# A change to a kernel

A Trainium2 kernel in raw Bass. Each change is traced through the code before it is run; then its result is given, and at the end why.

## The reference

~~~python
import numpy as np
import jax
import jax.numpy as jnp
def _softmax(x, axis=-1):
    return jax.nn.softmax(x, axis=axis)
def _gelu(x):
    return jax.nn.gelu(x, approximate=True)
def _silu(x):
    return jax.nn.silu(x)
def _sigmoid(x):
    return jax.nn.sigmoid(x)
def _layernorm(x, axis=-1, eps=1e-05):
    m = jnp.mean(x, axis=axis, keepdims=True)
    v = jnp.var(x, axis=axis, keepdims=True)
    return (x - m) / jnp.sqrt(v + eps)
def _scatter_add(tgt, idx, src, axis=0):
    return tgt.at[idx].add(src)
def _segment_sum(src, seg, n):
    return jax.ops.segment_sum(src, seg, n)
kernel_name = 'mk_rec_standalone_d1_rec_r8_b4fa67'
def setup_inputs(seed: int=0):
    np.random.seed(seed)
    _w = jnp.asarray
    def _rec_inputs():
        import jax
        import jax.numpy as jnp
        _rk = jax.random.key(seed)
        r_x = -9.29491e-05 + 1.00016 * jax.random.normal(jax.random.fold_in(_rk, 1), (2048, 39, 64), jnp.float32)
        return r_x
    r_x = _rec_inputs()
    def _L0_rec_setup():
        import jax, jax.numpy as jnp
        import numpy as np
        key = jax.random.key(seed)
        ks = jax.random.split(key, 4)
        B, F, D, A = (256, 39, 64, 64)
        x = jax.random.normal(ks[0], (B, F, D), dtype=jnp.float32)
        W_w = jax.random.normal(ks[1], (D, A), dtype=jnp.float32) * (1.0 / np.sqrt(D))
        b_w = jnp.zeros((A,), dtype=jnp.float32)
        W_h = jax.random.normal(ks[2], (A,), dtype=jnp.float32) * (1.0 / np.sqrt(A))
        b_h = jnp.zeros((1,), dtype=jnp.float32)
        W_p = jax.random.normal(ks[3], (D, 1), dtype=jnp.float32) * (1.0 / np.sqrt(D))
        b_p = jnp.zeros((1,), dtype=jnp.float32)
        return {'x': x, 'W_w': W_w, 'b_w': b_w, 'W_h': W_h, 'b_h': b_h, 'W_p': W_p, 'b_p': b_p}
    _L0_rec_all = _L0_rec_setup()
    _L0_rec_in = {k: v for k, v in _L0_rec_all.items() if k in ('W_w', 'b_w', 'W_h', 'b_h', 'W_p', 'b_p')}
    del _L0_rec_all
    return {'r_x': r_x, 'L0_rec_W_w': _L0_rec_in['W_w'], 'L0_rec_b_w': _L0_rec_in['b_w'], 'L0_rec_W_h': _L0_rec_in['W_h'], 'L0_rec_b_h': _L0_rec_in['b_h'], 'L0_rec_W_p': _L0_rec_in['W_p'], 'L0_rec_b_p': _L0_rec_in['b_p']}
def reference(r_x, L0_rec_W_w, L0_rec_b_w, L0_rec_W_h, L0_rec_b_h, L0_rec_W_p, L0_rec_b_p):
    import jax
    import jax.numpy as jnp
    def _L0_rec_ref(x, W_w, b_w, W_h, b_h, W_p, b_p):
        import jax, jax.numpy as jnp
        import numpy as np
        B, F, D = x.shape
        row, col = np.triu_indices(F, k=1)
        ip = x[:, row, :] * x[:, col, :]
        hidden = jax.nn.relu(jnp.einsum('bpd,da->bpa', ip, W_w) + b_w)
        logits = jnp.einsum('bpa,a->bp', hidden, W_h) + b_h[0]
        a = jax.nn.softmax(logits, axis=1)[:, :, None]
        pooled = jnp.sum(a * ip, axis=1)
        return pooled @ W_p + b_p
    y = _L0_rec_ref(r_x, L0_rec_W_w, L0_rec_b_w, L0_rec_W_h, L0_rec_b_h, L0_rec_W_p, L0_rec_b_p)
    return y
_drawn_inputs = setup_inputs
def setup_inputs(seed=0):
    import zlib
    import numpy as np
    out = dict(_drawn_inputs(seed))
    spreads = {'L0_rec_b_w': (0.0, 0.1)}
    factors = {}
    for name, (base, spread) in spreads.items():
        noise = np.random.default_rng([zlib.crc32(name.encode()), seed]).standard_normal(out[name].shape)
        drawn = base * np.exp(spread * noise) if base else spread * noise
        out[name] = jnp.asarray(drawn.astype(out[name].dtype))
    for name, factor in factors.items():
        out[name] = (out[name] * factor).astype(out[name].dtype)
    return out
~~~

## The kernel

This version passes the check below. Lines that stand in the diff are not repeated here, as marked.

~~~python
import concourse.bass as bass
from concourse import mybir
from contextlib import ExitStack
def bass_pairwise_attention_pooling(
    nc: bass.Bass,
    x: bass.AP,
    w_hidden: bass.AP,
    b_hidden: bass.AP,
    w_logit: bass.AP,
    b_logit: bass.AP,
    w_out: bass.AP,
    b_out: bass.AP,
# ... lines 13 to 19 stand in the diff
    BATCHES, FIELDS, D = x.shape
    A = w_hidden.shape[1]
    P = 2 * D
    assert P == 128 and A == D and FIELDS % 2 == 1
    HALF = BATCHES // 2
    OFFSETS = FIELDS // 2
# ... lines 26 to 51 stand in the diff
            return ctx.enter_context(nc.sbuf_tensor(name, shape, dt))
        def ps(name, shape):
            return ctx.enter_context(nc.psum_tensor(name, shape, fp32))
        def sem(name):
# ... lines 56 to 95 stand in the diff
        exps_ready = sem("exps_ready")
        pooled_ready = sem("pooled_ready")
# ... lines 98 to 104 stand in the diff
            def load(unit, slot):
# ... lines 106 to 132 stand in the diff
                    at = 32 * q + 16 * h
                    sp.dma_start(y_dram[q, h, :, :], y_all[at:at + GROUP_STEPS, :],
                                 allow_slow_non_contiguous=True).then_inc(y_stored, 16)
            sp.wait_ge(y_stored, 16 * 2 * QUADS)
        @block.gpsimd
        def _(pool):
            nc.gpsimd.memset(ident[:, :], 0.0).then_inc(ident_ready, 1)
            pool.wait_ge(ident_ready, 1)
            nc.gpsimd.affine_select(out=ident[:, :], in_=ident[:, :], compare_op=ALU.not_equal, fill=1.0,
# ... lines 142 to 283 stand in the diff
                        last = nc.tensor.matmul(z[col:col + A, q % 2, b, 0:cols.stop - cols.start],
                                                w_tiles[row:row + D, col:col + A],
# ... lines 286 to 359 stand in the diff
    import numpy as _np
    import concourse.bacc as _bacc
    from concourse import mybir as _mybir
    from concourse.bass_utils import run_bass_kernel_spmd as _run
    nc = _bacc.Bacc("TRN2", target_bir_lowering=False, num_devices=1)
    arrays, args = {}, []
    for name in _INS:
        a = _np.ascontiguousarray(inputs[name])
        arrays[f"in_{name}_dram"] = a
        args.append(nc.dram_tensor(f"in_{name}_dram", a.shape, _mybir.dt.from_np(a.dtype), kind="ExternalInput").ap())
    for i, (shape, dtype) in enumerate(_OUTS):
        dt = _mybir.dt.from_np(_np.dtype(dtype))
        args.append(nc.dram_tensor(f"out_{i}_dram", shape, dt, kind="ExternalOutput").ap())
    bass_pairwise_attention_pooling(nc, *args)
    r = _run(nc, [arrays], core_ids=[0])
    return r.results[0]["out_0_dram"]
~~~

## The check

Each version is built for the chip and then run in the instruction-level simulator with its race detector on. The run must end, and the outputs must be finite and agree with the reference within bounds. A version can fail by a data race, a semaphore race, a deadlock, NaN or inf, wrong values, a read of memory that it has not written, or a refusal by the build. The simulator fills memory that was never written with NaN and refuses most reads of bytes that still belong to an earlier tile. The race detector takes semaphore waits and drains, with what follows from them, as order. Queue order serves between TensorE's matmuls and transposes, except in the row-tile case below; on another engine it does not order a compute instruction's write after an earlier compute instruction's read, whatever the distance. It also counts as data races, when nothing orders them, two engines on one PSUM bank and 32-partition quadrant, reads included; two matmuls from different row tiles of one tiling mode into one bank and quadrant; and two Pool instructions in which different Q7 cores both read or both write the same 16 partitions, the cores being counted from each operand's start partition. A wait on an engine's compute instruction covers its earlier compute instructions. Most reads of SBUF or PSUM bytes last written under another tensor's name are refused, padding included.

## Change 1, to the kernel above

~~~diff
--- before.py
+++ after.py
@@ -13,7 +13,6 @@
     y: bass.AP,
 ):
     fp32 = mybir.dt.float32
-    bf16 = mybir.dt.bfloat16
     ALU = mybir.AluOpType
     ACT = mybir.ActivationFunctionType
     AX = mybir.AxisListType
@@ -26,26 +25,30 @@
     PAIRS = FIELDS * OFFSETS
     WIDE = FIELDS + OFFSETS
     QUADS = 4
-    BODY = 4
+    STEPS = HALF // QUADS
     GROUP_STEPS = P // 2 // QUADS
-    GROUP_BODIES = GROUP_STEPS // BODY
-    GROUPS = HALF // (GROUP_STEPS * QUADS)
-    BODIES = GROUPS * GROUP_BODIES
+    GROUPS = STEPS // GROUP_STEPS
+    GROUP_UNITS = GROUP_STEPS // 2
+    UNITS = STEPS // 2
     UNIT_DUOS = 2 * QUADS
-    UNITS = HALF // UNIT_DUOS
     CHUNKS = UNIT_DUOS // 2
     ROWS = 2 * FIELDS
-    HALF_DUOS = UNIT_DUOS // 2
+    AHEAD = 4
+    SLOTS = 4
+    assert GROUP_UNITS % SLOTS == 0 and GROUP_STEPS % AHEAD == 0
     BANK = 512
     HCOLS = (PAIRS + 1) // 2
     PARTS = (slice(0, HCOLS), slice(HCOLS, PAIRS))
-    ZCOLS = HCOLS + HCOLS % 2
     LOWEST = -3.0e38
-    LOGIT, VALUE, KINDS = (0, 1), 2, 3
-    XCOLS = slice(ZCOLS, ZCOLS + ROWS)
-    assert ZCOLS + ROWS <= BANK
+    XCOLS = slice(0, 2 * ROWS)
+    GCOLS = slice(2 * ROWS, 2 * ROWS + UNIT_DUOS // 2 * WIDE)
+    GROWS = D + FIELDS
+    assert GCOLS.stop <= BANK
     x_rows_dram = x.rearrange("(h c r) f d -> h (r f) c d", h=2, r=2)
     y_dram = y.rearrange("(h g t q) o -> q h t (g o)", h=2, g=GROUPS, q=QUADS)
+    gram = nc.dram_tensor("gram", [BATCHES, FIELDS, WIDE], fp32, kind="Internal").ap()
+    gram_units = gram.rearrange("(h n p j) i w -> h j i n p w", h=2, n=UNITS, j=2)
+    gram_rows = gram.rearrange("(h t q) i w -> h q t (i w)", h=2, q=QUADS)
     ctx = ExitStack()
     with ctx:
         def sb(name, shape, dt=fp32):
@@ -56,40 +59,46 @@
             return ctx.enter_context(nc.semaphore(name))
         w_tiles = sb("w_tiles", [P, P])
         b_col = sb("b_col", [P, 1])
-        head_cols = sb("head_cols", [P, KINDS, 32 + GROUP_STEPS - 1])
-        head_w = sb("head_w", [P, KINDS, BODY, 32])
+        wh_col = sb("wh_col", [P, 1])
+        wp_col = sb("wp_col", [P, 1])
         bh_col = sb("bh_col", [P, 1])
         bp_col = sb("bp_col", [P, 1])
+        head_w = sb("head_w", [P, GROUP_STEPS, 2, 32])
         ident = sb("ident", [ROWS, ROWS])
-        ones_row = sb("ones_row", [1, P], bf16)
-        zero_row = sb("zero_row", [1, HCOLS], bf16)
-        last_row = sb("last_row", [1, HCOLS], bf16)
-        x_rows = sb("x_rows", [ROWS, 2, CHUNKS, 2 * D])
-        x_wide = sb("x_wide", [P, 2, UNIT_DUOS, WIDE])
-        prod = sb("prod", [P, BODY, QUADS, PAIRS])
+        x_rows = sb("x_rows", [ROWS, SLOTS, CHUNKS, 2 * D])
+        x_wide = sb("x_wide", [P, SLOTS, UNIT_DUOS, WIDE])
+        x_scaled = sb("x_scaled", [P, 2, UNIT_DUOS, FIELDS])
+        prod = sb("prod", [P, AHEAD, QUADS, PAIRS])
         hidden = sb("hidden", [P, 2, QUADS, 2, HCOLS])
+        gram_out = sb("gram_out", [P, 2, 2, CHUNKS, WIDE])
+        values = sb("values", [P, 2, 2 * HCOLS])
         neg_max = sb("neg_max", [P, 1])
         exp_bias = sb("exp_bias", [P, 1])
         exps = sb("exps", [P, 2, HCOLS])
-        weighted = sb("weighted", [P, 2, HCOLS])
+        weighted = sb("weighted", [P, 2 * HCOLS])
         exp_sum = sb("exp_sum", [P, 1])
         pooled = sb("pooled", [P, 1])
         inv_sum = sb("inv_sum", [P, 1])
         y_all = sb("y_all", [P, GROUPS])
         z = ps("z", [P, 2, 2, BANK])
-        heads = ps("heads", [P, 2, 2, BANK])
+        logits = ps("logits", [P, 2, BANK])
+        cross = ps("cross", [P, 2, BANK])
         zeroed = sem("zeroed")
         params = sem("params")
+        head_w_ready = sem("head_w_ready")
         ident_ready = sem("ident_ready")
-        x_loaded = [sem("x_loaded0"), sem("x_loaded1")]
+        x_loaded = [sem(f"x_loaded{i}") for i in range(SLOTS)]
         x_transposed = sem("x_transposed")
         x_spread = sem("x_spread")
+        x_scaled_ready = sem("x_scaled_ready")
+        gram_ready = sem("gram_ready")
+        gram_copied = sem("gram_copied")
+        gram_written = [sem(f"gram_written{i}") for i in range(2)]
+        values_loaded = [sem(f"values_loaded{i}") for i in range(2)]
         prod_ready = sem("prod_ready")
         z_claimed = sem("z_claimed")
         z_ready = sem("z_ready")
         hidden_ready = sem("hidden_ready")
-        head_w_ready = sem("head_w_ready")
-        values_done = sem("values_done")
         logits_done = sem("logits_done")
         max_ready = sem("max_ready")
         bias_ready = sem("bias_ready")
@@ -98,7 +107,9 @@
         inv_ready = sem("inv_ready")
         y_ready = sem("y_ready")
         y_stored = sem("y_stored")
-        N_PARAMS = 14
+        N_PARAMS = 12
+        GRAM_DMAS = 4
+        VALUE_DMAS = 2 * QUADS
         block = ctx.enter_context(nc.Block())
         @block.sync
         def _(sp):
@@ -106,27 +117,54 @@
                 for h in range(2):
                     sp.dma_start(x_rows[:, slot, :, h * D:(h + 1) * D],
                                  x_rows_dram[h, :, bass.ds(unit * CHUNKS, CHUNKS), :]).then_inc(x_loaded[slot], 16)
-            load(0, 0)
-            load(1, 1)
-            sp.wait_ge(zeroed, 1)
-            for h in range(2):
-                rows = slice(h * D, (h + 1) * D)
-                for c in range(2):
-                    sp.dma_start(w_tiles[rows, c * A:(c + 1) * A], w_hidden).then_inc(params, 16)
-                sp.dma_start(b_col[rows, :], b_hidden.rearrange("(a o) -> a o", o=1)).then_inc(params, 16)
-                for b, kind in enumerate(LOGIT):
-                    at = GROUP_STEPS - 1 + GROUP_STEPS * (h ^ b)
-                    sp.dma_start(head_cols[rows, kind, at:at + 1],
-                                 w_logit.rearrange("(a o) -> a o", o=1)).then_inc(params, 16)
-                at = GROUP_STEPS - 1 + GROUP_STEPS * h
-                sp.dma_start(head_cols[rows, VALUE, at:at + 1], w_out).then_inc(params, 16)
-            for col, scalar in ((bh_col, b_logit), (bp_col, b_out)):
-                sp.dma_start(col[:, :],
-                             scalar.rearrange("(a o) -> a o", o=1).broadcast_to((P, 1))).then_inc(params, 16)
-            with sp.Fori(1, UNITS // 2) as u:
-                for slot in range(2):
-                    sp.wait_ge(x_transposed, 2 * u + slot - 1)
-                    load(2 * u + slot, slot)
+            def write_gram(unit, slot):
+                sp.wait_ge(gram_copied, unit + 1)
+                for j in range(2):
+                    for h in range(2):
+                        at = (h ^ j) * D
+                        sp.dma_start(gram_units[h, j, :, bass.ds(unit, 1), :, :],
+                                     gram_out[at:at + FIELDS, slot, j, :, :]).then_inc(gram_written[slot], 16)
+            def load_values(g, slot):
+                for written in gram_written:
+                    sp.wait_ge(written, 16 * GRAM_DMAS * (GROUP_UNITS // 2) * (g + 1))
+                for q in range(QUADS):
+                    for h in range(2):
+                        at = 32 * q + GROUP_STEPS * h
+                        first = gram_rows[h, q, bass.ds(GROUP_STEPS * g, GROUP_STEPS), 1:2]
+                        bands = bass.AP(first.tensor, first.offset,
+                                        [first.ap[0], [WIDE + 1, FIELDS], [1, OFFSETS]])
+                        sp.dma_start(values[at:at + GROUP_STEPS, slot, 0:PAIRS].rearrange(
+                            "p (i k) -> p i k", k=OFFSETS), bands).then_inc(values_loaded[slot], 16)
+            for unit in range(SLOTS):
+                load(unit, unit)
+                if unit == 0:
+                    for h in range(2):
+                        rows = slice(h * D, (h + 1) * D)
+                        for c in range(2):
+                            sp.dma_start(w_tiles[rows, c * A:(c + 1) * A], w_hidden).then_inc(params, 16)
+                        for col, vector in ((b_col, b_hidden.rearrange("(a o) -> a o", o=1)),
+                                            (wh_col, w_logit.rearrange("(a o) -> a o", o=1)), (wp_col, w_out)):
+                            sp.dma_start(col[rows, :], vector).then_inc(params, 16)
+                    for col, scalar in ((bh_col, b_logit), (bp_col, b_out)):
+                        sp.dma_start(col[:, :],
+                                     scalar.rearrange("(a o) -> a o", o=1).broadcast_to((P, 1))).then_inc(params, 16)
+            def group(g, pairs, last=False):
+                for m in range(GROUP_UNITS):
+                    unit = GROUP_UNITS * g + m
+                    if not (last and m >= GROUP_UNITS - SLOTS):
+                        sp.wait_ge(x_transposed, unit + 1)
+                        load(unit + SLOTS, m % SLOTS)
+                    if m == GROUP_UNITS - 1 and not (isinstance(g, int) and g < 2):
+                        sp.wait_ge(pooled_ready, g - 1)
+                    write_gram(unit, m % 2)
+                load_values(g, pairs)
+            group(0, 0)
+            group(1, 1)
+            with sp.Fori(1, GROUPS // 2 - 1) as k:
+                group(2 * k, 0)
+                group(2 * k + 1, 1)
+            group(GROUPS - 2, 0)
+            group(GROUPS - 1, 1, last=True)
             sp.wait_ge(y_ready, GROUPS)
             for q in range(QUADS):
                 for h in range(2):
@@ -142,142 +180,162 @@
                                     base=0, pattern=[[-1, ROWS]], channel_multiplier=1).then_inc(ident_ready, 1)
         @block.vector
         def _(dve):
-            nc.vector.memset(ones_row[:, :], 1.0)
-            nc.vector.memset(zero_row[:, :], 0.0)
-            nc.vector.memset(last_row[:, 0:HCOLS - 1], 0.0)
-            nc.vector.memset(last_row[:, HCOLS - 1:HCOLS], LOWEST)
-            nc.vector.memset(z[:, :, 1, PAIRS - HCOLS:ZCOLS], 0.0)
-            nc.vector.memset(head_cols[:, :, :], 0.0).then_inc(zeroed, 1)
-            def multiply(step, e):
-                slot, duo = e // 2, QUADS * (e % 2)
-                x0 = x_wide[:, slot, duo:duo + QUADS, 0:FIELDS]
-                one = bass.AP(x0.tensor, x0.offset, [x0.ap[0], x0.ap[1], [0, OFFSETS], x0.ap[2]])
-                x1 = x_wide[:, slot, duo:duo + QUADS, 1:1 + FIELDS]
-                other = bass.AP(x1.tensor, x1.offset, [x1.ap[0], x1.ap[1], [1, OFFSETS], x1.ap[2]])
-                dve.wait_ge(x_spread, 2 * (step - e) + 4 * (e // 2) + 4)
-                if not (isinstance(step, int) and step < BODY):
-                    dve.wait_ge(values_done, step - BODY + 1)
+            nc.vector.memset(cross[:, :, :], 0.0)
+            nc.vector.memset(z[:, :, 1, PAIRS - HCOLS:HCOLS], 0.0)
+            nc.vector.memset(logits[:, 1, PAIRS - HCOLS:HCOLS], LOWEST)
+            nc.vector.memset(values[:, :, PAIRS:2 * HCOLS], 0.0)
+            nc.vector.memset(head_w[:, :, :, :], 0.0).then_inc(zeroed, 1)
+            def spread(unit, slot):
+                dve.wait_ge(x_transposed, unit + 1)
+                x_cols = cross[:, :, XCOLS].rearrange("p j (r f) -> p j r f", f=FIELDS)
+                wide = x_wide[:, slot, :, :].rearrange("p (j r) f -> p j r f", j=2)
+                nc.vector.tensor_copy(wide[:, :, :, 0:FIELDS], x_cols).then_inc(x_spread, 1)
+                nc.vector.tensor_copy(wide[:, :, :, FIELDS:WIDE], x_cols[:, :, :, 0:OFFSETS]).then_inc(x_spread, 1)
+            def multiply(step, unit, slot, half):
+                x0 = x_wide[:, slot, QUADS * half:QUADS * (half + 1), 0:FIELDS]
+                one = bass.AP(x0.tensor, x0.offset, [x0.ap[0], x0.ap[1], x0.ap[2], [0, OFFSETS]])
+                x1 = x_wide[:, slot, QUADS * half:QUADS * (half + 1), 1:1 + FIELDS]
+                other = bass.AP(x1.tensor, x1.offset, [x1.ap[0], x1.ap[1], x1.ap[2], [1, OFFSETS]])
+                if half == 0:
+                    dve.wait_ge(x_spread, 2 * (unit + 1))
+                if not (isinstance(step, int) and step < AHEAD):
+                    dve.wait_ge(z_ready, QUADS * (step - AHEAD + 1))
                 nc.vector.tensor_tensor(
-                    prod[:, e, :, :].rearrange("p q (k i) -> p q k i", k=OFFSETS), one, other,
+                    prod[:, (2 * slot + half) % AHEAD, :, :].rearrange("p q (i k) -> p q i k", k=OFFSETS), one, other,
                     ALU.mult).then_inc(prod_ready, 1)
-            def pool_group(g):
-                dve.wait_ge(values_done, GROUP_STEPS * (g + 1))
+            def copy_gram(unit, slot, earlier):
+                dve.wait_ge(gram_ready, unit + 1)
+                if not (isinstance(earlier, int) and earlier == 0):
+                    dve.wait_ge(gram_written[slot], 16 * GRAM_DMAS * earlier)
+                nc.vector.tensor_copy(gram_out[0:GROWS, slot, :, :, :],
+                                      cross[0:GROWS, :, GCOLS].rearrange("p j (d w) -> p j d w", w=WIDE)
+                                      ).then_inc(gram_copied, 1)
+            def find_max(g):
                 dve.wait_ge(logits_done, GROUP_STEPS * (g + 1))
-                nc.vector.tensor_reduce(neg_max[:, :], heads[:, 0, :, 0:HCOLS], AX.XY, ALU.max,
+                nc.vector.tensor_reduce(neg_max[:, :], logits[:, :, 0:HCOLS], AX.XY, ALU.max,
                                         negate=True).then_inc(max_ready, 1)
                 dve.wait_ge(max_ready, g + 1)
                 nc.vector.tensor_scalar(exp_bias[:, :], neg_max[:, :], bh_col[:, 0:1], bh_col[:, 0:1],
                                         ALU.subtract, ALU.add).then_inc(bias_ready, 1)
+            def pool_group(g, slot, loads):
                 dve.wait_ge(exps_ready, g + 1)
-                nc.vector.tensor_tensor_reduce(out=weighted[:, :, :], in0=exps[:, :, :],
-                                               in1=heads[:, 1, :, 0:HCOLS], scale=1.0, scalar=0.0,
+                dve.wait_ge(values_loaded[slot], 16 * VALUE_DMAS * loads)
+                nc.vector.tensor_tensor_reduce(out=weighted[:, :], in0=exps[:, :, :].rearrange("p b n -> p (b n)"),
+                                               in1=values[:, slot, :], scale=1.0, scalar=0.0,
                                                op0=ALU.mult, op1=ALU.add, accum_out=pooled[:, :]).then_inc(pooled_ready, 1)
                 nc.vector.reciprocal(inv_sum[:, :], exp_sum[:, :]).then_inc(inv_ready, 1)
                 dve.wait_ge(pooled_ready, g + 1)
                 dve.wait_ge(inv_ready, g + 1)
                 nc.vector.tensor_scalar(y_all[:, bass.ds(g, 1)], pooled[:, :], inv_sum[:, 0:1], bp_col[:, 0:1],
                                         ALU.mult, ALU.add).then_inc(y_ready, 1)
-            def body(v):
-                for e in range(BODY):
-                    multiply(BODY * v + e, e)
-            body(0)
-            body(1)
-            with dve.Fori(2, GROUP_BODIES + 1) as v:
-                body(v)
-            pool_group(0)
-            with dve.Fori(1, GROUPS - 1) as g:
-                with dve.Fori(1, GROUP_BODIES + 1) as w:
-                    body(GROUP_BODIES * g + w)
-                pool_group(g)
-            with dve.Fori(BODIES - GROUP_BODIES + 1, BODIES) as v:
-                body(v)
-            pool_group(GROUPS - 1)
+            def unit_work(unit, slot, earlier, ended=None, parity=0, loads=0):
+                spread(unit, slot)
+                if ended is not None:
+                    find_max(ended)
+                multiply(2 * unit, unit, slot, 0)
+                if not (isinstance(unit, int) and unit < 2):
+                    copy_gram(unit - 2, slot % 2, earlier)
+                if ended is not None:
+                    pool_group(ended, parity, loads)
+                multiply(2 * unit + 1, unit, slot, 1)
+            spread(0, 0)
+            multiply(0, 0, 0, 0)
+            dve.wait_ge(params, 16 * N_PARAMS)
+            for h in range(2):
+                for b in range(2):
+                    first = head_w[h * D:(h + 1) * D, 0, b, GROUP_STEPS * (h ^ b):GROUP_STEPS * (h ^ b) + 1]
+                    spots = bass.AP(first.tensor, first.offset, [first.ap[0], [2 * 32 + 1, GROUP_STEPS], [1, 1]])
+                    w = wh_col[h * D:(h + 1) * D, 0:1]
+                    nc.vector.tensor_copy(spots, bass.AP(w.tensor, w.offset, [w.ap[0], [0, GROUP_STEPS], [1, 1]])
+                                          ).then_inc(head_w_ready, 1)
+            spread(1, 1)
+            multiply(1, 0, 0, 1)
+            multiply(2, 1, 1, 0)
+            multiply(3, 1, 1, 1)
+            unit_work(2, 2, 0)
+            def group(g, parity, loads):
+                for m in range(3, GROUP_UNITS + 3):
+                    unit, earlier = GROUP_UNITS * g + m, GROUP_UNITS // 2 * g + (m - 2) // 2
+                    if m == GROUP_UNITS + 2:
+                        unit_work(unit, m % SLOTS, earlier, ended=g, parity=parity, loads=loads)
+                    else:
+                        unit_work(unit, m % SLOTS, earlier)
+            group(0, 0, 1)
+            with dve.Fori(0, (GROUPS - 2) // 2) as k:
+                group(2 * k + 1, 1, k + 1)
+                group(2 * k + 2, 0, k + 2)
+            for unit in range(UNITS - GROUP_UNITS + 3, UNITS):
+                unit_work(unit, unit % SLOTS, unit // 2 - 1)
+            for unit in (UNITS - 2, UNITS - 1):
+                copy_gram(unit, unit % 2, unit // 2)
+            find_max(GROUPS - 1)
+            pool_group(GROUPS - 1, 1, GROUPS // 2)
         @block.scalar
         def _(act):
-            def spread(unit, slot, half):
-                x_cols = z[:, half, :, XCOLS].rearrange("p b (r f) -> p b r f", f=FIELDS)
-                duos = slice(half * HALF_DUOS, (half + 1) * HALF_DUOS)
-                wide = x_wide[:, slot, duos, :].rearrange("p (b r) f -> p b r f", b=2)
-                if not (isinstance(unit, int) and unit < 2):
-                    act.wait_ge(prod_ready, 2 * unit - 2)
-                nc.scalar.copy(wide[:, :, :, 0:FIELDS], x_cols).then_inc(x_spread, 1)
-                nc.scalar.copy(wide[:, :, :, FIELDS:WIDE], x_cols[:, :, :, 0:OFFSETS]).then_inc(x_spread, 1)
-            def place_heads(w, half):
-                first = head_cols[:, :, bass.ds(GROUP_STEPS - 1 - (BODY * w + 2 * half + 1), 32)]
-                windows = bass.AP(first.tensor, first.offset, [first.ap[0], first.ap[1], [1, 2], [1, 32]])
-                nc.scalar.copy(head_w[:, :, 2 - 2 * half:4 - 2 * half, :], windows).then_inc(head_w_ready, 1)
-            def rectify(step, parity, q, unit=None, slot=None):
+            def scale_x(unit, slot):
+                act.wait_ge(x_spread, 2 * (unit + 1))
+                nc.scalar.mul(x_scaled[:, slot % 2, :, :], x_wide[:, slot, :, 0:FIELDS],
+                              wp_col[:, 0:1]).then_inc(x_scaled_ready, 1)
+            def rectify(step, parity, q):
                 if q == 0 and not (isinstance(step, int) and step < 2):
                     act.wait_ge(logits_done, step - 1)
                 act.wait_ge(z_ready, QUADS * step + q + 1)
-                if unit is not None:
-                    spread(unit, slot, q % 2)
                 nc.scalar.activation(hidden[:, parity, q, :, :], z[:, q % 2, :, 0:HCOLS], ACT.Relu,
                                      bias=b_col[:, 0:1]).then_inc(hidden_ready, 1)
             def exponentials(g):
                 act.wait_ge(bias_ready, g + 1)
-                nc.scalar.activation(exps[:, :, :], heads[:, 0, :, 0:HCOLS], ACT.Exp, bias=exp_bias[:, 0:1],
+                if not (isinstance(g, int) and g == 0):
+                    act.wait_ge(pooled_ready, g)
+                    act.wait_ge(inv_ready, g)
+                nc.scalar.activation(exps[:, :, :], logits[:, :, 0:HCOLS], ACT.Exp, bias=exp_bias[:, 0:1],
                                      accum_out=exp_sum[:, :]).then_inc(exps_ready, 1)
-            def body(group, w, last=False, ended=None):
-                v = GROUP_BODIES * group + w
-                for e in range(BODY):
-                    step = BODY * v + e
+            def group(g, ended=None, last=False):
+                for s in range(GROUP_STEPS):
+                    step = GROUP_STEPS * g + s
                     for q in range(QUADS):
-                        unit, slot = None, None
-                        if e % 2 == 1 and q >= 2 and not (isinstance(v, int) and 2 * v + 3 + e // 2 >= UNITS):
-                            unit, slot = 2 * v + 3 + e // 2, (1 + e // 2) % 2
-                        if not (last and e == BODY - 1):
-                            rectify(step + 1, (e + 1) % 2, q, unit, slot)
-                        if e == 0 and q == 0:
-                            place_heads(w, 1)
-                        if e == 2 and q == 0 and not last:
-                            place_heads(0 if isinstance(w, int) and w == GROUP_BODIES - 1 else w + 1, 0)
-                        if e == 0 and q == 0 and ended is not None:
+                        rectify(step, s % 2, q)
+                        if s == 0 and q == 2 and ended is not None:
                             exponentials(ended)
-            for unit in range(2):
-                act.wait_ge(x_transposed, unit + 1)
-                for half in range(2):
-                    spread(unit, unit % 2, half)
-            act.wait_ge(x_transposed, 3)
-            for half in range(2):
-                spread(2, 0, half)
+                        if s == 0 and q == 3 and isinstance(g, int) and g == 0:
+                            scale_x(1, 1)
+                        if s % 2 == 1 and q == 0 and not (last and (s + 3) // 2 >= GROUP_UNITS):
+                            scale_x(GROUP_UNITS * g + (s + 3) // 2, (s + 3) // 2 % SLOTS)
             act.wait_ge(params, 16 * N_PARAMS)
-            place_heads(0, 0)
-            for q in range(QUADS):
-                rectify(0, 0, q)
-            body(0, 0)
-            with act.Fori(1, GROUP_BODIES - 1) as w:
-                body(0, w)
-            body(0, GROUP_BODIES - 1)
+            scale_x(0, 0)
+            group(0)
             with act.Fori(1, GROUPS - 1) as g:
-                body(g, 0, ended=g - 1)
-                with act.Fori(1, GROUP_BODIES - 1) as w:
-                    body(g, w)
-                body(g, GROUP_BODIES - 1)
-            body(GROUPS - 1, 0, ended=GROUPS - 2)
-            with act.Fori(1, GROUP_BODIES - 2) as w:
-                body(GROUPS - 1, w)
-            body(GROUPS - 1, GROUP_BODIES - 2)
-            body(GROUPS - 1, GROUP_BODIES - 1, last=True)
+                group(g, ended=g - 1)
+            group(GROUPS - 1, ended=GROUPS - 2, last=True)
             exponentials(GROUPS - 1)
         @block.tensor
         def _(pe):
-            def transpose_half(slot, half):
-                for b in range(2):
-                    last = nc.tensor.transpose(z[:, half, b, XCOLS], x_rows[:, slot, 2 * half + b, :], ident[:, :])
-                return last
-            def hidden_layer(step, e, q, slot=None, loads=None):
+            def transpose(unit, slot, loads):
+                if not (isinstance(unit, int) and unit < 3):
+                    pe.wait_ge(gram_copied, unit - 2)
+                pe.wait_ge(x_loaded[slot], 32 * loads)
+                for c in range(CHUNKS):
+                    last = nc.tensor.transpose(cross[:, c // 2, ROWS * (c % 2):ROWS * (c % 2 + 1)],
+                                               x_rows[:, slot, c, :], ident[:, :])
+                last.then_inc(x_transposed, 1)
+            def gram_matrices(unit, slot, spread_units):
+                pe.wait_ge(x_spread, 2 * spread_units)
+                pe.wait_ge(x_scaled_ready, unit + 1)
+                nc.tensor.sem_inc(z_claimed, 1)
+                for duo in range(UNIT_DUOS):
+                    j, p = duo % 2, duo // 2
+                    for h in range(2):
+                        row, col = h * D, (h ^ j) * D
+                        last = nc.tensor.matmul(
+                            cross[col:col + FIELDS, j, GCOLS.start + p * WIDE:GCOLS.start + (p + 1) * WIDE],
+                            x_scaled[row:row + D, slot % 2, duo, :], x_wide[row:row + D, slot, duo, :],
+                            start=True, stop=True, tile_position=(row, col))
+                last.then_inc(gram_ready, 1)
+            def hidden_layer(step, e, q):
                 if q == 0:
                     pe.wait_ge(prod_ready, step + 1)
                 if not (isinstance(step, int) and QUADS * step + q < 2):
                     pe.wait_ge(hidden_ready, QUADS * step + q - 1)
-                    nc.tensor.sem_inc(z_claimed, 1)
-                if slot is not None:
-                    if q == 2:
-                        pe.wait_ge(x_loaded[slot], 32 * loads)
-                    transposed = transpose_half(slot, q % 2)
-                    if q == 3:
-                        transposed.then_inc(x_transposed, 1)
+                nc.tensor.sem_inc(z_claimed, 1)
                 for b, cols in enumerate(PARTS):
                     for h in range(2):
                         row, col = h * D, (h ^ b) * A
@@ -286,74 +344,50 @@
                                                 prod[row:row + D, e, q, cols],
                                                 start=True, stop=True, tile_position=(row, col))
                 last.then_inc(z_ready, 1)
-            def open_group(g):
-                if not (isinstance(g, int) and g == 0):
-                    pe.wait_ge(pooled_ready, g)
-                for kind in range(2):
-                    for b in range(2):
-                        row = last_row if kind == 0 and b == 1 else zero_row
-                        nc.tensor.matmul(heads[:, kind, b, 0:HCOLS], ones_row[:, :], row[:, :],
-                                         start=True, stop=False, skip_group_check=True)
-            def value_head(e):
+            def logit_head(step, s):
+                pe.wait_ge(hidden_ready, QUADS * (step + 1))
                 for b, cols in enumerate(PARTS):
                     for q in range(QUADS):
-                        last = nc.tensor.matmul(heads[32 * q:32 * q + 32, 1, b, 0:cols.stop - cols.start],
-                                                head_w[:, VALUE, BODY - 1 - e, :], prod[:, e, q, cols],
-                                                start=False, stop=True, skip_group_check=True,
-                                                tile_position=(0, 32 * q))
-                last.then_inc(values_done, 1)
-            def logit_head(step, e):
-                pe.wait_ge(hidden_ready, QUADS * (step + 1))
-                for b, kind in enumerate(LOGIT):
-                    for q in range(QUADS):
-                        last = nc.tensor.matmul(heads[32 * q:32 * q + 32, 0, b, 0:HCOLS - b],
-                                                head_w[:, kind, BODY - 1 - e, :],
-                                                hidden[:, e % 2, q, b, 0:HCOLS - b],
-                                                start=False, stop=True, skip_group_check=True,
+                        last = nc.tensor.matmul(logits[32 * q:32 * q + 32, b, 0:cols.stop - cols.start],
+                                                head_w[:, s, b, :],
+                                                hidden[:, s % 2, q, b, 0:cols.stop - cols.start],
+                                                start=s == 0, stop=True, skip_group_check=True,
                                                 tile_position=(0, 32 * q))
                 last.then_inc(logits_done, 1)
-            def body(v, opens=None, last=False):
-                for e in range(BODY):
-                    step = BODY * v + e
-                    slot, loads = None, None
-                    if e % 2 == 1 and not (isinstance(v, int) and 2 * v + 3 + e // 2 >= UNITS):
-                        slot, loads = (1 + e // 2) % 2, v + 2 + e // 2
-                    for q in range(QUADS):
-                        if q == 2:
-                            if e % 2 == 0:
-                                pe.wait_ge(head_w_ready, 2 * v + 1 + e // 2)
-                            if not (e == 0 and opens is not None):
-                                value_head(e)
-                        if not (last and e == BODY - 1):
-                            hidden_layer(step + 1, (e + 1) % BODY, q, slot if q >= 2 else None, loads)
-                    if e == 0 and opens is not None:
-                        open_group(opens)
-                        value_head(e)
-                    logit_head(step, e)
+            def group(g, last=False):
+                first = isinstance(g, int) and g == 0
+                for s in range(GROUP_STEPS):
+                    step = GROUP_STEPS * g + s
+                    hidden_layer(step, s % AHEAD, 0)
+                    hidden_layer(step, s % AHEAD, 1)
+                    if not (first and s == 0):
+                        if s == 1 and not first:
+                            pe.wait_ge(exps_ready, g)
+                        logit_head(step - 1, (s - 1) % GROUP_STEPS)
+                    hidden_layer(step, s % AHEAD, 2)
+                    hidden_layer(step, s % AHEAD, 3)
+                    unit = GROUP_UNITS * g + s // 2
+                    if first and s == 0:
+                        pe.wait_ge(x_spread, 4)
+                        transpose(2, 2, 1)
+                    if s % 2 == 0:
+                        ahead = UNITS if last and s // 2 + 3 > GROUP_UNITS else unit + 3
+                        gram_matrices(unit, s // 2 % SLOTS, ahead)
+                    elif not (last and s // 2 + 3 >= GROUP_UNITS):
+                        m = s // 2 + 3
+                        transpose(unit + 3, m % SLOTS, 2 * g + m // SLOTS + 1)
             pe.wait_ge(ident_ready, 2)
             pe.wait_ge(zeroed, 1)
-            for unit in range(3):
-                pe.wait_ge(x_loaded[unit % 2], 32 * (unit // 2 + 1))
-                if unit > 0:
-                    pe.wait_ge(x_spread, 4 * unit)
-                transpose_half(unit % 2, 0)
-                transpose_half(unit % 2, 1).then_inc(x_transposed, 1)
-            pe.wait_ge(x_spread, 12)
+            transpose(0, 0, 1)
+            pe.wait_ge(x_spread, 2)
+            transpose(1, 1, 1)
             pe.wait_ge(params, 16 * N_PARAMS)
-            for q in range(QUADS):
-                hidden_layer(0, 0, q)
-            body(0, opens=0)
-            with pe.Fori(1, GROUP_BODIES) as v:
-                body(v)
+            pe.wait_ge(head_w_ready, 4)
+            group(0)
             with pe.Fori(1, GROUPS - 1) as g:
-                body(GROUP_BODIES * g, opens=g)
-                with pe.Fori(1, GROUP_BODIES) as w:
-                    body(GROUP_BODIES * g + w)
-            body(BODIES - GROUP_BODIES, opens=GROUPS - 1)
-            with pe.Fori(BODIES - GROUP_BODIES + 1, BODIES - 2) as v:
-                body(v)
-            body(BODIES - 2)
-            body(BODIES - 1, last=True)
+                group(g)
+            group(GROUPS - 1, last=True)
+            logit_head(STEPS - 1, GROUP_STEPS - 1)
 _INS = ['r_x', 'L0_rec_W_w', 'L0_rec_b_w', 'L0_rec_W_h', 'L0_rec_b_h', 'L0_rec_W_p', 'L0_rec_b_p']
 _OUTS = [((2048, 1), 'float32')]
 def kernel(**inputs):
~~~

### Trace

1. Inventory in diff order.
   - bf16 is dropped. Constants after the change: STEPS 256, GROUP_STEPS 16, GROUPS 16, GROUP_UNITS 8, UNITS 128, SLOTS 4, AHEAD 4, HCOLS 371, XCOLS 0:156, GCOLS 156:388, GROWS 103.
   - A DRAM tensor `gram` gets two views. New SBUF: `x_scaled`, `gram_out`, `values`, `wh_col`, `wp_col`, and a reshaped `head_w`.
   - PSUM `heads` becomes `logits` (2 banks) and `cross` (2 banks), beside `z` (4 banks).
   - New semaphores cover scaling, gram, gram copies, writes and value loads. N_PARAMS is 12.
   - SP gains gram stores and value loads. DVE takes `spread` and `copy_gram`. ACT takes `scale_x`. PE takes `gram_matrices` and a new `transpose`.

2. Space and constants. PSUM is 4+2+2 = 8 banks. The large SBUF items are `prod` 47424 bytes, `hidden` 23744, `x_rows` 8192 and `x_wide` 7424, far under the limit. Params per h: 2 weight tiles + 3 columns = 5, twice, plus 2 scalars = 12, matching N_PARAMS.

3. Indexing. Batch in a half is `8*unit + duo`. Gram stores use `p = duo//2`, `j = duo%2`, as does `gram_units`. The band address `1 + 59*i + k` equals row i, column i+1+k, at most 57 < 58. The products use the same `(i k)` order, so `exps` flattened lines up with `values`. Pair 741 is padding: `logits` 370 in bank 1 is LOWEST and `values` 741 is 0. The values agree.

4. Store shape. `gram_units[h, j, :, bass.ds(unit, 1), :, :]` is [39,1,4,58] against [39,4,58] in `gram_out`. Element counts agree. The Trainium skill does not say whether a unit dimension is refused, so no finding rests on it.

5. Row tiles. Gram uses `row = h*64, col = (h ^ j)*64` into bank j. Bank 0 gets row 0 into partitions 0-38 and row 64 into 64-102; bank 1 is crossed. Each bank and quadrant sees one row tile of this mode, so no tile conflict arises. `logits` uses full-height row tiles at columns 32q.

6. DMA semaphores. Each unit adds 4*16 = 64 to `gram_written[slot]`, and a group adds 256 per slot, equal to `16 * GRAM_DMAS * 4`. `copy_gram(u)` waits for all earlier stores of its slot, and the next store waits on that copy, so one unit is in flight per slot. `values_loaded` gains 128 per load; a reload waits `pooled_ready` ≥ g-1, the pooling of g-2. Loads of x follow `x_transposed`. No ambiguous wait is seen.

7. `logits` sharing. `find_max` waits `logits_done`, ACT waits `bias_ready`, and PE waits `exps_ready` before the s=0 head, which opens with `start=s == 0`. The three engines are chained there.

8. Could the pipeline block at a group change? For g=0, DVE reaches `unit_work(10, ended=0)`. `find_max(0)` needs `logit_head(15)`, issued during step 16 before gram(8). PE at step 17 waits `exps_ready` 1, which ACT gives after `rectify(16, q=2)`. `pool_group(0)` needs gram stores through unit 7, copied in `unit_work(9)`. Nothing waits backwards.

9. `cross` banks, start. `transpose(1)` waits `x_spread` 2 and `transpose(2)` waits 4. gram(0) waits `x_spread` 6, past spread(2). `copy_gram(0)` waits `gram_ready` 1, and `transpose(3)` waits `gram_copied` 1. Then gram(1) follows that wait on the PE queue. This closes for the first trips.

10. `cross`, middle. After gram(u) at an even s, the odd s issues `transpose(u+3)`, whose first line is `pe.wait_ge(gram_copied, unit - 2)`, i.e. u+1: copies 0..u are done. gram(u+1) comes next on PE, so its overwrite of GCOLS follows the read. That wait is the only one on `gram_copied` in the tensor block; `gram_matrices` itself waits on `x_spread` and `x_scaled_ready` only.

11. `cross`, last group (g=15, units 120-127). The branch `elif not (last and s // 2 + 3 >= GROUP_UNITS)` issues a transpose for s//2 = 4: `transpose(127)`, waiting `gram_copied` ≥ 125, copies 0..124. gram(125) is therefore safe. For s//2 = 5, 8 >= 8 removes the transpose and with it the wait for copy 125. Is gram(126) at step 252 ordered after `copy_gram(125)` some other way?

12. Candidates for that order.
   - gram(126) waits `x_spread` 256, i.e. spread(127). In `unit_work(127)` DVE issues spread(127), multiply(254), then `copy_gram(125)`. The spread comes before the copy, so it covers only copy 124.
   - `hidden_layer(252)` waits `prod_ready` 253, in `unit_work(126)`, earlier still.
   - `x_scaled_ready` 127 comes from ACT, which waits on `x_spread` and, through rectify, on z and logits; none follows copy 125.
   - `hidden_ready` and `logits_done` chains stem from step 251 or 252 products.
   - Group 14's `exps_ready` follows `find_max(14)` in `unit_work(122)`.

   None reaches `copy_gram(125)`. The other way, that copy waits `gram_ready` 126, gram(125) only, so it may run while gram(126) writes columns 156:388 of the same two banks.

13. The same for gram(127) at step 254. `hidden_layer(254)` waits `prod_ready` 255, which is multiply(254), still before copy 125. `copy_gram(126)` sits after multiply(255) in DVE's tail behind its wait for `gram_ready` ≥ 127. The skill's PSUM page says engines on one bank and quadrant need a semaphore between them, reads included; here the bytes coincide as well.

14. Remaining places. `x_scaled` reuse: `scale_x(2)` follows `z_ready` 5, after gram(0) on PE. `x_wide` reuse: spread(u) follows `copy_gram(u-4)`, hence gram(u-4), and later z waits cover the multiplies. `hidden` reuse waits `logits_done`. `gram_out` partitions 39-63 hold the memset zeros of `cross`. These close.

15. Weighing. No refusal, hang or unwritten read is established on the printed lines. The tail of the last group loses the `gram_copied` order, leaving PE writes and DVE reads of `cross` unordered on every schedule. Wrong values for unit 125 or 126 could follow, but the unordered access itself should be reported first. The forecast is a data race on `cross` between the last gram matrices and `copy_gram`.

Verdict before the run: it fails with a data race (chance of passing: 6 in 100).

### Result

The version failed with a data race.

~~~text
PsumBankConflict: PSUM bank conflict (core 0): PE WRITE(cross) and the earlier DVE READ(cross) both use PSUM bank 6, partitions 0-31, and nothing orders them: the earlier instruction is DVE instruction #736 and engine PE is only synchronized with DVE instructions through #734.
Prior Instruction I-1741 : DVE TensorCopy wait:S[gram_written1]>=3968 out=[dt.float32@gram_out_set+464:[[928, 103], [1, 464]]] in=[dt.float32@cross_set+156:[[1024, 103], [512, 2], [1, 232]]]  update:S[gram_copied]++1
Current Instruction I-4803 :  PE Matmult out=[dt.float32@cross_set+156:[[1024, 39], [1, 58]]] in=[dt.float32@x_wide_set+928:[[1856, 64], [1, 58]], dt.float32@x_scaled_set:[[624, 64], [1, 39]]] start_tensor_calc=True stop_tensor_calc=True tile_size=(64, 64) tile_position=(0, 0) 
~~~

## Trying a fix

Steps 11 and 12 found it: `gram_written1>=3968` is 64*62, so DVE #736 is `copy_gram(125)`; PE writing from `x_wide_set+928` is gram(126), synchronized through #734 only. `gram_matrices` must wait for copies 0..unit-1 itself, which also mends step 13's gram(127).

~~~diff
--- before.py
+++ after.py
@@ -321,4 +321,6 @@
                 pe.wait_ge(x_spread, 2 * spread_units)
                 pe.wait_ge(x_scaled_ready, unit + 1)
+                if not (isinstance(unit, int) and unit == 0):
+                    pe.wait_ge(gram_copied, unit)
                 nc.tensor.sem_inc(z_claimed, 1)
                 for duo in range(UNIT_DUOS):
~~~

The wait orders gram(126) after `copy_gram(125)` and gram(127) after `copy_gram(126)`; earlier units already had that count from `transpose`. The new risk is a deadlock, yet `copy_gram(126)` needs gram 126, `multiply(255)` with `z_ready` 1008 from step 251, and old stores, all independent of gram(127). No buffer or DMA count changes. A fault hidden behind the first report remains possible, but the other reuses of `cross`, `x_wide` and `values` close on recount. Chance of passing: 87 in 100.

The patched version passed the check.

The pass confirms that waiting for `gram_copied` at `unit` cures gram(126) and, by the code, gram(127); the patched version was not run on a chip. For units 1 to 125 the wait repeats a count that `transpose` had supplied and adds no order. The unsafe overlap with the two late copies goes. "`gram_matrices` must wait" is too strong: a wait in `group` before its call would serve too.

## Why change 1 failed

The deciding rule is in the Trainium skill's PSUM page: accesses by two engines to one bank and quadrant need a semaphore. Before the change, the transposes issued in `hidden_layer` wrote `z` behind `hidden_ready` waits, and neither `cross` nor its DVE reader existed. The fault exists on a chip too: accesses that collide raise an error and can return wrong data, and columns 156:388 could be overwritten before they are read (not run).

The trace in hindsight. Steps 11 and 12 decided it and hold. Recounted: gram(126) stands at step 16·15 + 12 = 252, and multiply(254) lies between the second spread copy and `copy_gram(125)`, which fits #734 and #736.

Step 13's second overlap, gram(127) against `copy_gram(126)`, is not named by the message; the patched version closes it with the wait for 127. Step 4's doubt about the unit dimension is settled: the build accepted it, since the program reached the simulator and the patched version passed.

To carry over. When a wait that protects a buffer rides on an optional instruction, such as a prefetching transpose, run the final trips in which that instruction is skipped and check that each later overwrite still waits for the last reader.
